# Expert tile table stored one record per tile, and the register loads on the SP and PE queues that read it

A Trainium2 kernel in raw Bass, reviewed for correctness before it was run.

## The reference

~~~python
import numpy as np
import jax
import jax.numpy as jnp
def _softmax(x, axis=-1):
    return jax.nn.softmax(x, axis=axis)
def _gelu(x):
    return jax.nn.gelu(x, approximate=True)
def _silu(x):
    return jax.nn.silu(x)
def _sigmoid(x):
    return jax.nn.sigmoid(x)
def _layernorm(x, axis=-1, eps=1e-05):
    m = jnp.mean(x, axis=axis, keepdims=True)
    v = jnp.var(x, axis=axis, keepdims=True)
    return (x - m) / jnp.sqrt(v + eps)
def _scatter_add(tgt, idx, src, axis=0):
    return tgt.at[idx].add(src)
def _segment_sum(src, seg, n):
    return jax.ops.segment_sum(src, seg, n)
kernel_name = 'mk_vit_tower_d1_tok_img1024_r4_3bfeac'
def setup_inputs(seed: int=0):
    np.random.seed(seed)
    _w = jnp.asarray
    def _rec_inputs():
        import jax
        import jax.numpy as jnp
        _rk = jax.random.key(seed)
        x = -7.10856e-05 + 0.999911 * jax.random.normal(jax.random.fold_in(_rk, 1), (16, 4, 128, 256), jnp.float32)
        return x
    x = _rec_inputs()
    def _L0_tok_setup():
        import jax, jax.numpy as jnp
        import numpy as np
        NUM_GROUPS = 4
        IN_CHANNELS = 128
        HIDDEN = IN_CHANNELS // 4
        key = jax.random.key(seed)
        ks = jax.random.split(key, 5)
        B, G, C, D = (32, NUM_GROUPS, IN_CHANNELS, 256)
        x = jax.random.normal(ks[0], (B, G, C, D), dtype=jnp.float32)
        w1 = jax.random.normal(ks[1], (HIDDEN, C), dtype=jnp.float32) / np.sqrt(C)
        b1 = jnp.zeros((HIDDEN,), dtype=jnp.float32)
        w2 = jax.random.normal(ks[2], (C * G, HIDDEN), dtype=jnp.float32) / np.sqrt(HIDDEN)
        b2 = jnp.zeros((C * G,), dtype=jnp.float32)
        return {'x': x, 'w1': w1, 'b1': b1, 'w2': w2, 'b2': b2}
    _L0_tok_all = _L0_tok_setup()
    _L0_tok_in = {k: v for k, v in _L0_tok_all.items() if k in ('w1', 'b1', 'w2', 'b2')}
    del _L0_tok_all
    def _L0_attn_setup():
        import jax, jax.numpy as jnp
        import numpy as np
        from math import sqrt
        NUM_HEADS = 16
        key = jax.random.key(seed)
        ks = jax.random.split(key, 5)
        B, S, H = (2, 512, 256)
        scale = 0.02
        return {'x': jax.random.normal(ks[0], (B, S, H), dtype=jnp.float32), 'W_qkv': jax.random.normal(ks[1], (3 * H, H), dtype=jnp.float32) * scale, 'b_qkv': jax.random.normal(ks[2], (3 * H,), dtype=jnp.float32) * scale, 'W_o': jax.random.normal(ks[3], (H, H), dtype=jnp.float32) * scale, 'b_o': jax.random.normal(ks[4], (H,), dtype=jnp.float32) * scale}
    _L0_attn_all = _L0_attn_setup()
    _L0_attn_in = {k: v for k, v in _L0_attn_all.items() if k in ('W_qkv', 'b_qkv', 'W_o', 'b_o')}
    del _L0_attn_all
    def _L0_ffn_setup():
        import jax, jax.numpy as jnp
        import numpy as np
        from jax import lax
        HIDDEN = 256
        INTER = 128
        E = 64
        K = 6
        G = 8
        TG = 4
        NSH = 2
        ISH = INTER * NSH
        def _moe_forward(hidden_states, gate_w, gate_bias, eg_w, eu_w, ed_w, sg_w, su_w, sd_w):
            B, S, H = hidden_states.shape
            x = hidden_states.reshape(-1, H)
            T = x.shape[0]
            shared = jax.nn.silu(x @ sg_w.T) * (x @ su_w.T) @ sd_w.T
            logits = x @ gate_w.T
            scores = jax.nn.sigmoid(logits) + gate_bias
            group_scores = scores.reshape(T, G, E // G).max(axis=-1)
            _, sel_groups = lax.top_k(group_scores, TG)
            group_mask = jnp.zeros((T, G), scores.dtype).at[jnp.arange(T)[:, None], sel_groups].set(1.0)
            mask = jnp.repeat(group_mask, E // G, axis=1)
            masked_scores = scores * mask
            topk_w, topk_i = lax.top_k(masked_scores, K)
            topk_w = topk_w / (topk_w.sum(axis=-1, keepdims=True) + 1e-08)
            comb = jnp.zeros((T, E), x.dtype).at[jnp.arange(T)[:, None], topk_i].add(topk_w)
            h = jax.nn.silu(jnp.einsum('th,eih->eti', x, eg_w)) * jnp.einsum('th,eih->eti', x, eu_w)
            routed = jnp.einsum('eti,ehi,te->th', h, ed_w, comb)
            return (shared + routed).reshape(B, S, H)
        key = jax.random.key(seed)
        ks = jax.random.split(key, 9)
        s = 0.02
        return {'hidden_states': jax.random.normal(ks[0], (1, 256, HIDDEN), jnp.float32), 'gate_w': jax.random.normal(ks[1], (E, HIDDEN), jnp.float32) * s, 'gate_bias': jnp.zeros((E,), jnp.float32), 'eg_w': jax.random.normal(ks[2], (E, INTER, HIDDEN), jnp.float32) * s, 'eu_w': jax.random.normal(ks[3], (E, INTER, HIDDEN), jnp.float32) * s, 'ed_w': jax.random.normal(ks[4], (E, HIDDEN, INTER), jnp.float32) * s, 'sg_w': jax.random.normal(ks[5], (ISH, HIDDEN), jnp.float32) * s, 'su_w': jax.random.normal(ks[6], (ISH, HIDDEN), jnp.float32) * s, 'sd_w': jax.random.normal(ks[7], (HIDDEN, ISH), jnp.float32) * s}
    _L0_ffn_all = _L0_ffn_setup()
    _L0_ffn_in = {k: v for k, v in _L0_ffn_all.items() if k in ('gate_w', 'gate_bias', 'eg_w', 'eu_w', 'ed_w', 'sg_w', 'su_w', 'sd_w')}
    del _L0_ffn_all
    return {'x': x, 'L0_tok_w1': _L0_tok_in['w1'], 'L0_tok_b1': _L0_tok_in['b1'], 'L0_tok_w2': _L0_tok_in['w2'], 'L0_tok_b2': _L0_tok_in['b2'], 'L0_attn_W_qkv': _L0_attn_in['W_qkv'], 'L0_attn_b_qkv': _L0_attn_in['b_qkv'], 'L0_attn_W_o': _L0_attn_in['W_o'], 'L0_attn_b_o': _L0_attn_in['b_o'], 'L0_ffn_gate_w': _L0_ffn_in['gate_w'], 'L0_ffn_gate_bias': _L0_ffn_in['gate_bias'], 'L0_ffn_eg_w': _L0_ffn_in['eg_w'], 'L0_ffn_eu_w': _L0_ffn_in['eu_w'], 'L0_ffn_ed_w': _L0_ffn_in['ed_w'], 'L0_ffn_sg_w': _L0_ffn_in['sg_w'], 'L0_ffn_su_w': _L0_ffn_in['su_w'], 'L0_ffn_sd_w': _L0_ffn_in['sd_w']}
def reference(x, L0_tok_w1, L0_tok_b1, L0_tok_w2, L0_tok_b2, L0_attn_W_qkv, L0_attn_b_qkv, L0_attn_W_o, L0_attn_b_o, L0_ffn_gate_w, L0_ffn_gate_bias, L0_ffn_eg_w, L0_ffn_eu_w, L0_ffn_ed_w, L0_ffn_sg_w, L0_ffn_su_w, L0_ffn_sd_w):
    import jax
    import jax.numpy as jnp
    def _L0_tok_ref(x, w1, b1, w2, b2):
        import jax, jax.numpy as jnp
        import numpy as np
        NUM_GROUPS = 4
        IN_CHANNELS = 128
        HIDDEN = IN_CHANNELS // 4
        B, G, C, D = x.shape
        w = x.sum(axis=1).mean(axis=2)
        h = jax.nn.gelu(w @ w1.T + b1)
        w = h @ w2.T + b2
        w = w.reshape(B, C, G).transpose(2, 0, 1)
        w = jax.nn.softmax(w, axis=0)
        out = jnp.einsum('bgcd,gbc->bcd', x, w)
        return out
    def _L0_attn_ref(x, W_qkv, b_qkv, W_o, b_o):
        import jax, jax.numpy as jnp
        import numpy as np
        from math import sqrt
        NUM_HEADS = 16
        B, S, H = x.shape
        nh = NUM_HEADS
        hd = H // nh
        qkv = x @ W_qkv.T + b_qkv
        Q, K, V = (qkv[..., :H], qkv[..., H:2 * H], qkv[..., 2 * H:])
        Q = Q.reshape(B, S, nh, hd)
        K = K.reshape(B, S, nh, hd)
        V = V.reshape(B, S, nh, hd)
        scores = jnp.einsum('bqhd,bkhd->bhqk', Q, K)
        causal = jnp.tril(jnp.ones((S, S), dtype=bool))
        scores = jnp.where(causal, scores, -jnp.inf)
        probs = jax.nn.softmax(scores / sqrt(hd), axis=-1)
        out = jnp.einsum('bkhd,bhqk->bqhd', V, probs)
        out = out.reshape(B, S, H)
        return out @ W_o.T + b_o
    def _L0_ffn_ref(hidden_states, gate_w, gate_bias, eg_w, eu_w, ed_w, sg_w, su_w, sd_w):
        import jax, jax.numpy as jnp
        import numpy as np
        from jax import lax
        HIDDEN = 256
        INTER = 128
        E = 64
        K = 6
        G = 8
        TG = 4
        NSH = 2
        ISH = INTER * NSH
        def _moe_forward(hidden_states, gate_w, gate_bias, eg_w, eu_w, ed_w, sg_w, su_w, sd_w):
            B, S, H = hidden_states.shape
            x = hidden_states.reshape(-1, H)
            T = x.shape[0]
            shared = jax.nn.silu(x @ sg_w.T) * (x @ su_w.T) @ sd_w.T
            logits = x @ gate_w.T
            scores = jax.nn.sigmoid(logits) + gate_bias
            group_scores = scores.reshape(T, G, E // G).max(axis=-1)
            _, sel_groups = lax.top_k(group_scores, TG)
            group_mask = jnp.zeros((T, G), scores.dtype).at[jnp.arange(T)[:, None], sel_groups].set(1.0)
            mask = jnp.repeat(group_mask, E // G, axis=1)
            masked_scores = scores * mask
            topk_w, topk_i = lax.top_k(masked_scores, K)
            topk_w = topk_w / (topk_w.sum(axis=-1, keepdims=True) + 1e-08)
            comb = jnp.zeros((T, E), x.dtype).at[jnp.arange(T)[:, None], topk_i].add(topk_w)
            h = jax.nn.silu(jnp.einsum('th,eih->eti', x, eg_w)) * jnp.einsum('th,eih->eti', x, eu_w)
            routed = jnp.einsum('eti,ehi,te->th', h, ed_w, comb)
            return (shared + routed).reshape(B, S, H)
        return _moe_forward(hidden_states, gate_w, gate_bias, eg_w, eu_w, ed_w, sg_w, su_w, sd_w)
    h = _L0_tok_ref(x, L0_tok_w1, L0_tok_b1, L0_tok_w2, L0_tok_b2)
    h = h + _L0_attn_ref(_layernorm(h, axis=-1), L0_attn_W_qkv, L0_attn_b_qkv, L0_attn_W_o, L0_attn_b_o)
    h = h + _L0_ffn_ref(_layernorm(h, axis=-1), L0_ffn_gate_w, L0_ffn_gate_bias, L0_ffn_eg_w, L0_ffn_eu_w, L0_ffn_ed_w, L0_ffn_sg_w, L0_ffn_su_w, L0_ffn_sd_w)
    return h
_drawn_inputs = setup_inputs
def setup_inputs(seed=0):
    import zlib
    import numpy as np
    out = dict(_drawn_inputs(seed))
    spreads = {'L0_tok_b1': (0.0, 0.1), 'L0_tok_b2': (0.0, 0.1), 'L0_ffn_gate_bias': (0.0, 0.787)}
    factors = {'L0_attn_b_qkv': 3.736,
     'L0_ffn_gate_w': 6.736,
     'L0_ffn_eg_w': 5.882,
     'L0_ffn_eu_w': 5.801,
     'L0_ffn_ed_w': 5.799,
     'L0_ffn_sg_w': 4.535,
     'L0_ffn_su_w': 4.487,
     'L0_ffn_sd_w': 4.494}
    for name, (base, spread) in spreads.items():
        noise = np.random.default_rng([zlib.crc32(name.encode()), seed]).standard_normal(out[name].shape)
        drawn = base * np.exp(spread * noise) if base else spread * noise
        out[name] = jnp.asarray(drawn.astype(out[name].dtype))
    for name, factor in factors.items():
        out[name] = (out[name] * factor).astype(out[name].dtype)
    return out
~~~

## The kernel before

This version passed the check below.

Parts that the change does not touch are left out, as marked.

~~~python
import concourse.bass as bass
from concourse import mybir
from contextlib import ExitStack
F32 = mybir.dt.float32
BF16 = mybir.dt.bfloat16
I32 = mybir.dt.int32
ALU = mybir.AluOpType
ACT = mybir.ActivationFunctionType
AX = mybir.AxisListType.X
P = 128
NB = 16
NG = 4
D = 256
KT = D // P
TOKENS = NB * P
HID = 32
HEADS, HD = 16, 16
GH = 4
NGRP = HEADS // GH
E, INTER, TOPK = 64, 128, 6
EG, TOPG = 8, 4
EPS = 1e-5
BIG = 3.0e38
NEG = -1.0e30
REGION = TOKENS + P
SLOTS = E * REGION
ROW = D + 2 * TOPK + 1
W_AT, S_AT, ID_AT = D, D + TOPK, D + 2 * TOPK
NTILES = (TOKENS * TOPK - E) // P + E
U = 8
NT = -(-NTILES // U) * U
RING = 8
NACC = 4
WCOLS = KT * 2 * INTER + D
_at = 0
C_AT = {}
for _name, _n in (("ident", P), ("causal", P), ("before", P), ("head", 8), ("ebase", E), ("ids", NB),
                  ("pad", ROW), ("upto", E), ("tile", NT), ("part", 1)):
    C_AT[_name] = (_at, _n)
    _at += _n
C_COLS = _at
def wait(eng, sem, n):
    if not isinstance(n, int) or n > 0:
        eng.wait_ge(sem, n)
def build(nc, x, w1t, b1, w2t, b2, wqkv, bqk, bv, wo, bo, gate, gbias, sgu, sd, wexp, const, out):
    ds = bass.ds
    slots_dram = nc.dram_tensor("slot_rows", (SLOTS + P, ROW), F32, kind="Internal").ap()
    acc_dram = [nc.dram_tensor(f"acc{a}", (TOKENS + P, D), F32, kind="Internal").ap() for a in range(NACC)]
    with ExitStack() as ctx:
        def sb(name, shape, dt=F32):
            return ctx.enter_context(nc.sbuf_tensor(name, shape, dt))
        def psum(name):
            return ctx.enter_context(nc.psum_tensor(name, [P, 512], F32))
        def sem(name):
            return ctx.enter_context(nc.semaphore(name))
        const_sb = sb("const_sb", [P, C_COLS])
        def c(name, rows=P):
            at, n = C_AT[name]
            return const_sb[0:rows, at:at + n]
        ident = c("ident")
        ident_b = sb("ident_b", [P, P], BF16)
# ... lines 62 to 111 left out
        row = sb("row", [P, 2, ROW])
        x2t = sb("x2t", [P, KT, P])
        gth = sb("gth", [P, E])
        score = sb("score", [P, E])
        gmx = sb("gmx", [P, EG + TOPG])
        gmx8 = sb("gmx8", [P, 8])
        gmr = sb("gmr", [P, EG + TOPG])
        gsel = sb("gsel", [P, EG])
        masked = sb("masked", [P, 2, E + 2])
        top8 = sb("top8", [P, 8])
        topr = sb("topr", [P, E + 2])
        tsum = sb("tsum", [P, 1])
        tinv = sb("tinv", [P, 2])
        sel_b = sb("sel_b", [P, 2, E], BF16)
        selsum = sb("selsum", [P, E], BF16)
        key0 = sb("key0", [P, E])
        key = sb("key", [P, E])
        key8 = sb("key8", [P, 8])
        wraw = sb("wraw", [P, TOPK])
        wjunk = sb("wjunk", [P, TOPK, E])
        slot_ix = sb("slot_ix", [P, 2, TOPK], I32)
        sth = sb("sth", [P, D])
        sga = sb("sga", [P, D])
        sh = sb("sh", [P, D])
        sht = sb("sht", [P, KT, P])
        acc_sb = sb("acc_sb", [P, 2, D])
        cnt_i = sb("cnt_i", [E, 2], I32)
        nt_f = sb("nt_f", [E, 3])
        nt_b = sb("nt_b", [E, 1], BF16)
        cum = sb("cum", [E, 1])
        past = sb("past", [E, NT])
        pad_ix = sb("pad_ix", [1, E], I32)
        tab = sb("tab", [1, 4, NT])
        tabf = sb("tabf", [1, 4, NT + 1])
        tab_i = sb("tab_i", [1, 4, NT], I32)
        rank_i = sb("rank_i", [1, NT], I32)
        myslot = sb("myslot", [P, NT])
        flat = x_sb[:].rearrange("p b g d -> p (b g d)")
        wring = flat[:, 0:RING * WCOLS].rearrange("p (r n) -> p r n", r=RING)
        xring = flat[:, RING * WCOLS:RING * WCOLS + U * ROW].rearrange("p (r n) -> p r n", r=U)
        xt = sb("xt", [P, 2, KT, P])
        silu = sb("silu", [P, 2, INTER])
        hm = sb("hm", [P, 2, INTER])
        ht = sb("ht", [P, 2, P])
        wtile = sb("wtile", [P, NACC, 1])
        wtj = sb("wtj", [P, NACC, TOPK])
        y = sb("y", [P, NACC, D])
        ps = [psum(f"ps{i}") for i in range(8)]
        psS, psT, psO, psA, psX, psC = ps[0:2], ps[2:4], ps[4], ps[5], ps[6], ps[7]
        s = {}
        def S(name):
            if name not in s:
                s[name] = sem(name)
            return s[name]
        weights_in = [S(f"weights_in{i}") for i in range(15)]
        const_in = S("const_in")
        x_in = [S(f"x_in{i}") for i in range(4)]
        for name in ("consts_ready", "zeros_ready", "sum_act", "sum_dve", "tok_chain", "tok_hid", "tok_tanh", "tok_h",
                     "tok_w", "tok_shift", "tok_exp", "tok_ready",
                     "a_chain", "ln1_done", "xn_transposed", "xnt_ready", "qk_done", "qk_ready", "kmask_ready",
                     "v_done", "v_ready",
                     "scores_done", "max_done", "shift_done", "exp_done", "prob_transposed", "probt_ready",
                     "pv_done", "ot_ready", "ot_turned", "c2_chain", "o_ready", "o_transposed", "ont_ready",
                     "proj_done", "c5_chain", "x2_ready", "x2_transposed", "x2t_ready", "gate_done", "gu_done",
                     "gate_tanh", "gu_tanh", "sh_chain", "sh_ready", "sh_transposed", "sht_ready", "shared_done",
                     "acc0_ready", "g_chain", "sel_ready", "pos_done", "key_read", "d_chain", "row_ready",
                     "t_chain", "t_count", "t_cum", "t_past", "t_rows", "t_rowf", "t_bcast", "tab_ready",
                     "pad_ready", "myslot_ready",
                     "xt_done", "xt_ready", "up_done", "silu_done", "h_ready", "h_turned", "ht_ready",
                     "down_done", "wt_done", "y_ready", "fin_ready"):
            S(name)
        scattered = [S(f"scattered{i}") for i in range(2)]
        acc0_in = [S(f"acc0_in{i}") for i in range(2)]
        acc_zero = S("acc_zero")
        padded = S("padded")
        w_in = [S(f"w_in{q}") for q in range(U)]
        xt_in = [S(f"xt_in{q}") for q in range(U)]
        added = [S(f"added{a}") for a in range(NACC)]
        fin_in = [S(f"fin_in{i}") for i in range(2)]
        fin_out = [S(f"fin_out{i}") for i in range(2)]
        CH = 4 * D
        NCH = TOKENS * D // P // CH
        fin_sb = flat.rearrange("p (i a n) -> p i a n", a=NACC, n=CH)
        block = ctx.enter_context(nc.Block())
        def image_loop(eng, step, first, last):
            for b in range(first, 4):
                step(b, b % 2)
            with eng.Fori(2, 7) as i:
                for par in range(2):
                    step(2 * i + par, par)
            for b in range(14, last + 1):
                step(b, b % 2)
        def has(b, lo=0, hi=NB - 1):
            return not isinstance(b, int) or lo <= b <= hi
        def tile_loop(eng, step, first, last):
            for t in range(first, U):
                step(0, t, t)
            with eng.Fori(1, NT // U - 1) as i:
                for q in range(U):
                    step(i, q, U * i + q)
            for t in range(NT - U, last + 1):
                step(NT // U - 1, t - (NT - U), t)
        @block.sync
        def _(sp):
            sp.dma_start(const_sb[:], const).then_inc(const_in, 16)
            sp.dma_start(w1_sb[:], w1t).then_inc(weights_in[0], 16)
            sp.dma_start(b1_sb[:], b1).then_inc(weights_in[1], 16)
            for j in range(4):
                sp.dma_start(x_sb[:, 4 * j:4 * j + 4, :, :].rearrange("p b g d -> p (b g) d"),
                             x[4 * j:4 * j + 4].rearrange("b g c d -> c (b g) d")).then_inc(x_in[j], 16)
            sp.dma_start(w2_sb[:], w2t).then_inc(weights_in[2], 16)
            sp.dma_start(b2_sb[:], b2).then_inc(weights_in[3], 16)
            sp.dma_start(wqkv_sb[:], wqkv).then_inc(weights_in[4], 16)
            sp.dma_start(bqk_sb[:], bqk).then_inc(weights_in[5], 16)
            sp.dma_start(bv_sb[:], bv.to_broadcast([P, D])).then_inc(weights_in[6], 16)
            sp.dma_start(wo_sb[:], wo).then_inc(weights_in[7], 16)
            sp.dma_start(bo_sb[:], bo.to_broadcast([P, D])).then_inc(weights_in[8], 16)
            sp.dma_start(gbias_sb[:], gbias.to_broadcast([P, E])).then_inc(weights_in[9], 16)
            sp.dma_start(gate_sb[:], gate).then_inc(weights_in[10], 16)
            sp.dma_start(sgu_sb[:], sgu).then_inc(weights_in[11], 16)
            sp.dma_start(sd_sb[:], sd).then_inc(weights_in[12], 16)
            sp.wait_ge(const_in, 16)
            sp.wait_ge(S("zeros_ready"), 1)
            for a in range(NACC):
                if a:
                    for j in range(4):
                        sp.dma_start(acc_dram[a][j * 512:(j + 1) * 512, :].rearrange("(p n) d -> p (n d)", p=P),
                                     zeros[:]).then_inc(acc_zero, 16)
                sp.dma_start(acc_dram[a][TOKENS:TOKENS + P, :], zeros[:, 0:D]).then_inc(acc_zero, 16)
            sp.dma_start(slots_dram[SLOTS:SLOTS + P, :], c("pad")).then_inc(acc_zero, 16)
            def store_acc0(b, par):
                d = b - 2
                if has(d):
                    sp.wait_ge(S("acc0_ready"), d + 1)
                    sp.dma_start(acc_dram[0][ds(d * P, P), :], acc_sb[:, par, :]).then_inc(acc0_in[par], 16)
            image_loop(sp, store_acc0, 0, NB + 1)
            sp.wait_ge(S("pad_ready"), 1)
            with sp.Fori(0, E) as e:
                at = sp.value_load(pad_ix[0:1, ds(e, 1)], min_val=0, max_val=SLOTS - P)
                sp.dma_start(slots_dram[ds(at, P), :], c("pad")).then_inc(padded, 16)
            sp.wait_ge(padded, 16 * E)
            sp.wait_ge(acc_zero, 16 * (NACC * 5 - 4 + 1))
            for par in range(2):
                sp.wait_ge(scattered[par], 16 * TOPK * NB // 2)
                sp.wait_ge(acc0_in[par], 16 * NB // 2)
            sp.wait_ge(S("tab_ready"), 4)
            def load_tile(i, q, t):
                wait(sp, S("down_done"), t - RING + 1)
                ex = sp.value_load(tab_i[0:1, 1, ds(t, 1)], min_val=0, max_val=E - 1)
                slot = sp.value_load(tab_i[0:1, 2, ds(t, 1)], min_val=0, max_val=RING - 1)
                fresh = sp.value_load(tab_i[0:1, 3, ds(t, 1)], min_val=0, max_val=1)
                sp.dma_start(wring[:, ds(slot, 1), :], wexp[ds(ex, 1)].rearrange("a p d -> p a d"),
                             cond=fresh).then_inc(w_in[q], 16)
                wait(sp, added[q % NACC], 16 * ((U * i + q - q % NACC) // NACC - 1) if isinstance(i, int)
                     else 16 * (2 * i + q // NACC - 1))
                at = sp.value_load(tab_i[0:1, 0, ds(t, 1)], min_val=0, max_val=SLOTS)
                sp.dma_start(xring[:, q, :], slots_dram[ds(at, P), :]).then_inc(xt_in[q], 16)
            tile_loop(sp, load_tile, 0, NT - 1)
            for a in range(NACC):
                sp.wait_ge(added[a], 16 * (NT // NACC))
            for j in range(NCH):
                for a in range(NACC):
                    sp.dma_start(fin_sb[:, j, a, :], acc_dram[a][j * 4 * P:(j + 1) * 4 * P, :].rearrange(
                        "(p n) d -> p (n d)", p=P)).then_inc(fin_in[j % 2], 16)
                if j:
                    sp.wait_ge(S("fin_ready"), j)
                    sp.dma_start(out[(j - 1) * 4 * P:j * 4 * P, :].rearrange("(p n) d -> p (n d)", p=P),
                                 fin_sb[:, j - 1, 0, :]).then_inc(fin_out[(j - 1) % 2], 16)
            sp.wait_ge(S("fin_ready"), NCH)
            sp.dma_start(out[(NCH - 1) * 4 * P:NCH * 4 * P, :].rearrange("(p n) d -> p (n d)", p=P),
                         fin_sb[:, NCH - 1, 0, :]).then_inc(fin_out[(NCH - 1) % 2], 16)
            for k in range(2):
                sp.wait_ge(fin_out[k], 16 * NCH // 2)
        @block.gpsimd
        def _(pool):
            nc.gpsimd.memset(zeros[:], 0.0).then_inc(S("zeros_ready"), 1)
            pool.wait_ge(const_in, 16)
            def step(b, par):
                d, a = b - 2, b + 1
                if has(d):
                    pool.wait_ge(S("row_ready"), d + 1)
                    pool.sem_inc(S("pool_step"), 1)
                    for k in range(TOPK):
                        nc.gpsimd.indirect_dma_start(
                            out=slots_dram, out_offset=bass.IndirectOffsetOnAxis(ap=slot_ix[:, par, k:k + 1], axis=0),
                            in_=row[:, par, :], in_offset=None).then_inc(scattered[par], 16)
                if has(a):
                    q = 1 - par
                    pool.wait_ge(S("qk_ready"), 4 * a + 4)
                    wait(pool, S("scores_done"), NGRP * (a - 1))
# ... lines 302 to 307 left out
            def add_tile(i, q, t):
# ... lines 309 to 313 left out
                nc.gpsimd.indirect_dma_start(
                    out=acc_dram[a],
                    out_offset=bass.IndirectOffsetOnAxis(ap=xring[:, q, ID_AT:ID_AT + 1].bitcast(I32), axis=0),
                    in_=y[:, a, :], in_offset=None, compute_op=ALU.add).then_inc(added[a], 16)
            tile_loop(pool, add_tile, 0, NT - 1)
        @block.scalar
# ... lines 320 to 415 left out
        def _(dve):
# ... lines 417 to 421 left out
            def start(chain):
                dve.sem_clear(S(chain))
                return [0]
            dve.wait_ge(const_in, 16)
            nc.vector.tensor_copy(ident_b[:], ident)
# ... lines 427 to 436 left out
            nc.vector.memset(nt_f[:, 0:1], 1.0)
            nc.vector.memset(tabf[:, 2, 0:1], -1.0)
            nc.vector.memset(vaug[:, :, :, HD:HD + 1], 1.0).then_inc(S("consts_ready"), 1)
            dve.wait_ge(weights_in[9], 16)
            link(nc.vector.tensor_scalar(gbias_half[:], gbias_sb[:], 0.5, None, ALU.add), "tok_chain", 0, tok)
            for j in range(4):
                dve.wait_ge(x_in[j], 16)
# ... lines 444 to 459 left out
            link(nc.vector.scalar_tensor_tensor(
                out=wtok[:], in0=psA[:, 0:NG * NB].rearrange("p (g b) -> p b g", g=NG), scalar=0.5,
                in1=b2_sb[:].unsqueeze(1).to_broadcast([P, NB, NG]), op0=ALU.mult, op1=ALU.add),
                "tok_chain", 0, tok)
            link(nc.vector.tensor_reduce(wsm[:, 0, :], wtok[:], axis=AX, op=ALU.max), "tok_chain", 0, tok)
            nc.vector.tensor_tensor(wshift[:], wtok[:], wsm[:, 0, :].unsqueeze(2).to_broadcast([P, NB, NG]),
                                    ALU.subtract).then_inc(S("tok_shift"), 1)
# ... lines 467 to 469 left out
            link(nc.vector.tensor_tensor(wtok[:], wexpd[:], wsm[:, 2, :].unsqueeze(2).to_broadcast([P, NB, NG]),
                                         ALU.mult), "tok_chain", 0, tok)
            def norm(free, src, dst, st, mv, rs, chain, base, n, done):
                link(nc.vector.bn_stats(st[:], src), chain, base, n)
                link(nc.vector.bn_aggr(mv[:], st[:]), chain, base, n)
                v, y, r, z = rs[:, 0:1], rs[:, 1:2], rs[:, 2:3], rs[:, 3:4]
                link(nc.vector.tensor_scalar(v, mv[:, 1:2], EPS, None, ALU.add), chain, base, n)
                link(nc.vector.tensor_single_scalar(z.bitcast(I32), v.bitcast(I32), 1, ALU.arith_shift_right),
                     chain, base, n)
                link(nc.vector.tensor_scalar(y.bitcast(I32), z.bitcast(I32), -1.0, float(0x5F3759DF), ALU.mult,
                                             ALU.add), chain, base, n)
                link(nc.vector.scalar_tensor_tensor(out=r, in0=y, scalar=v, in1=y, op0=ALU.mult, op1=ALU.mult),
# ... lines 482 to 490 left out
                free()
                nc.vector.tensor_scalar(dst, src, mv[:, 0:1], y, ALU.subtract, ALU.mult).then_inc(
                    S(done), 1)
            def mix_norm(a, q):
                n, base = start("a_chain"), 0
                hb = h_all[:, ds(a, 1), :].rearrange("p a d -> p (a d)")
                def xg(g):
                    return x_sb[:, ds(a, 1), g, :].rearrange("p a d -> p (a d)")
                def wg(g):
                    return wtok[:, ds(a, 1), g:g + 1].rearrange("p a d -> p (a d)")
                link(nc.vector.tensor_scalar(hb, xg(0), wg(0), None, ALU.mult), "a_chain", base, n)
                for g in range(1, NG):
                    link(nc.vector.scalar_tensor_tensor(out=hb, in0=xg(g), scalar=wg(g), in1=hb, op0=ALU.mult,
                                                        op1=ALU.add), "a_chain", base, n)
                norm(lambda: wait(dve, S("xn_transposed"), a - 1), hb, xn[:, q, :], st1, mv1, rs1, "a_chain", base, n, "ln1_done")
            def softmax_shift(b, g):
                n, sp = NGRP * b + g, g % 2
                s3 = psS[sp][:].rearrange("p (a k) -> p a k", a=GH)
                dve.wait_ge(S("scores_done"), n + 1)
                nc.vector.tensor_reduce(smax[:, sp, :], s3, axis=AX, op=ALU.max).then_inc(S("max_done"), 1)
                dve.wait_ge(S("max_done"), n + 1)
                wait(dve, S("exp_done"), n - 1)
# ... lines 513 to 530 left out
            def residual_norm(cc, q):
                n, base = start("c5_chain"), 0
                hb = h_all[:, ds(cc, 1), :].rearrange("p a d -> p (a d)")
                dve.wait_ge(S("proj_done"), cc + 1)
                link(nc.vector.tensor_tensor(proj[:], psC[:, D:2 * D], bo_sb[:], ALU.add), "c5_chain", base, n)
# ... lines 536 to 545 left out
            def route(cc, q):
# ... lines 547 to 552 left out
                lk(nc.vector.tensor_reduce(gmx[:, 0:EG], score[:].rearrange("p (g e) -> p g e", g=EG), axis=AX,
                                           op=ALU.max))
                lk(nc.vector.max(gmx8[:], gmx[:]))
                lk(nc.vector.match_replace(gmr[:], gmx8[:], gmx[:], -BIG))
                lk(nc.vector.tensor_scalar(gsel[:], gmr[:, 0:EG], -BIG, None, ALU.is_equal))
                mk = masked[:, q, :]
                lk(nc.vector.tensor_tensor(mk[:, 0:E].rearrange("p (g e) -> p g e", g=EG),
                                           score[:].rearrange("p (g e) -> p g e", g=EG),
                                           gsel[:].unsqueeze(2).to_broadcast([P, EG, EG]), ALU.mult))
                lk(nc.vector.max(top8[:], mk))
                lk(nc.vector.match_replace(topr[:], top8[:], mk, -BIG))
                lk(nc.vector.reduce_sum(tsum[:], top8[:, 2:8], axis=AX))
                lk(nc.vector.tensor_scalar(tsum[:], tsum[:], 1e-8, None, ALU.add))
                lk(nc.vector.reciprocal(tinv[:, q:q + 1], tsum[:]))
                lk(nc.vector.tensor_scalar(sel_b[:, q, :], topr[:, 0:E], -BIG, None, ALU.is_equal))
                nc.vector.tensor_copy(row[:, q, ID_AT:ID_AT + 1].bitcast(I32),
                                      c("ids")[:, ds(cc, 1)].bitcast(I32)).then_inc(S("sel_ready"), 1)
            def place(d, q):
                n, base = start("d_chain"), 0
# ... lines 572 to 577 left out
                lk(nc.vector.tensor_tensor(key[:], key0[:], sel_b[:, q, :], ALU.mult))
                lk(nc.vector.max(key8[:], key[:]))
                nc.vector.tensor_scalar(slot_ix[:, q, :], key8[:, 0:TOPK], 1.0, None, ALU.subtract)
                nc.vector.tensor_scalar(row[:, q, S_AT:S_AT + TOPK], key8[:, 0:TOPK], 1.0, None, ALU.subtract)
                for k in range(TOPK):
                    lk(nc.vector.scalar_tensor_tensor(
                        out=wjunk[:, k, :], in0=key[:], scalar=key8[:, k:k + 1], in1=masked[:, q, 0:E],
                        op0=ALU.is_equal, op1=ALU.mult, accum_out=wraw[:, k:k + 1]))
                nc.vector.tensor_scalar(row[:, q, W_AT:W_AT + TOPK], wraw[:], tinv[:, q:q + 1], None,
                                        ALU.mult).then_inc(S("row_ready"), 1)
            def acc0(d, q):
                dve.wait_ge(S("shared_done"), d + 1)
                wait(dve, acc0_in[q], 8 * (d - q))
                nc.vector.tensor_tensor(acc_sb[:, q, :], psC[:, D:2 * D],
                                        h_all[:, ds(d, 1), :].rearrange("p a d -> p (a d)"), ALU.add).then_inc(
                    S("acc0_ready"), 1)
            dve.wait_ge(weights_in[6], 16)
# ... lines 595 to 612 left out
                if has(b - 1):
                    residual_norm(b - 1, q)
                if has(b):
                    softmax_shift(b, 3)
                if has(b + 2):
                    mix_norm(b + 2, par)
                if has(b - 1):
                    shared_act(b - 1)
                    route(b - 1, q)
            image_loop(dve, step, -1, NB + 1)
            tn = [0]
            def lt(ins):
                link(ins, "t_chain", 0, tn)
            dve.wait_ge(S("t_count"), 1)
            lt(nc.vector.tensor_scalar(cnt_i[:, 0:1], psX[0:E, 0:1], float(P - 1), None, ALU.add))
            lt(nc.vector.tensor_single_scalar(cnt_i[:, 1:2], cnt_i[:, 0:1], 7, ALU.arith_shift_right))
            lt(nc.vector.tensor_copy(nt_f[:, 1:2], cnt_i[:, 1:2]))
            nc.vector.tensor_scalar(nt_f[:, 2:3], nt_f[:, 1:2], 0.0, None, ALU.is_gt)
            lt(nc.vector.scalar_tensor_tensor(out=tab[:, 0, 0:E], in0=psX[0:1, E:2 * E], scalar=-1.0,
                                              in1=c("ebase", 1), op0=ALU.add, op1=ALU.add))
            nc.vector.tensor_copy(pad_ix[:], tab[:, 0, 0:E]).then_inc(S("pad_ready"), 1)
            nc.vector.tensor_copy(nt_b[:], nt_f[:, 1:2]).then_inc(S("t_rows"), 1)
            dve.wait_ge(S("t_cum"), 1)
            lt(nc.vector.tensor_copy(cum[:], psX[0:E, 0:1]))
            nc.vector.tensor_scalar(past[:], c("tile", E), cum[:, 0:1], None, ALU.is_ge).then_inc(S("t_rows"), 1)
            dve.wait_ge(S("t_past"), 1)
            ex, before, rank = (psX[0:1, k * NT:(k + 1) * NT] for k in range(3))
            lt(nc.vector.tensor_tensor(tab[:, 1, :], c("tile", 1), before, ALU.subtract))
            lt(nc.vector.tensor_scalar(tab[:, 1, :], tab[:, 1, :], float(P), None, ALU.mult))
            lt(nc.vector.scalar_tensor_tensor(out=tab[:, 2, :], in0=ex, scalar=float(REGION), in1=tab[:, 1, :],
                                              op0=ALU.mult, op1=ALU.add))
            nc.vector.tensor_scalar(tab[:, 3, :], tab[:, 2, :], float(SLOTS), None, ALU.min).then_inc(
                S("t_rowf"), 1)
            dve.wait_ge(S("t_rowf"), 1)
            nc.vector.tensor_copy(tab_i[:, 0, :], tab[:, 3, :]).then_inc(S("tab_ready"), 1)
            nc.vector.tensor_scalar(tab_i[:, 1, :], ex, float(E - 1), None, ALU.min).then_inc(S("tab_ready"), 1)
            lt(nc.vector.tensor_copy(rank_i[:], rank))
            lt(nc.vector.tensor_copy(tabf[:, 2, 1:NT + 1], rank))
            nc.vector.tensor_single_scalar(tab_i[:, 2, :], rank_i[:], RING - 1, ALU.bitwise_and).then_inc(
                S("tab_ready"), 1)
            nc.vector.tensor_tensor(tab_i[:, 3, :], tabf[:, 2, 1:NT + 1], tabf[:, 2, 0:NT],
                                    ALU.not_equal).then_inc(S("tab_ready"), 1)
            dve.wait_ge(S("t_bcast"), 1)
            nc.vector.tensor_scalar(myslot[:], psC[:, 0:NT], c("part"), None, ALU.add).then_inc(
                S("myslot_ready"), 1)
            dve.wait_ge(S("myslot_ready"), 1)
            def tile_step(i, q, t):
                if has(t, 0, NT - 1):
                    dve.wait_ge(xt_in[q], 16 * i + 16)
                    wait(dve, S("y_ready"), t - NACC + 1)
                    nc.vector.scalar_tensor_tensor(
                        out=wtj[:, q % NACC, :], in0=xring[:, q, S_AT:S_AT + TOPK], scalar=myslot[:, ds(t, 1)],
                        in1=xring[:, q, W_AT:W_AT + TOPK], op0=ALU.is_equal, op1=ALU.mult,
                        accum_out=wtile[:, q % NACC, :]).then_inc(S("wt_done"), 1)
                    dve.wait_ge(S("silu_done"), t + 1)
                    wait(dve, S("h_turned"), t - 1)
                    nc.vector.tensor_tensor(hm[:, q % 2, :], silu[:, q % 2, :], psS[q % 2][:, INTER:2 * INTER],
                                            ALU.mult).then_inc(S("h_ready"), 1)
                v, a = t - 2, (q - 2) % NACC
                if has(v, 0, NT - 1):
                    dve.wait_ge(S("down_done"), t - 1)
                    dve.wait_ge(S("wt_done"), t - 1)
                    turn = (2 * i + (q - 2) // NACC)
                    wait(dve, added[a], 16 * turn)
                    nc.vector.tensor_scalar(y[:, a, :], ps[6 + q % 2][:, 0:D], wtile[:, a, :], None,
                                            ALU.mult).then_inc(S("y_ready"), 1)
            tile_loop(dve, tile_step, 0, NT + 1)
            fch = [0]
            for j in range(NCH):
                dve.wait_ge(fin_in[j % 2], 16 * NACC * (j // 2 + 1))
                nc.vector.tensor_tensor(fin_sb[:, j, 0, :], fin_sb[:, j, 0, :], fin_sb[:, j, 1, :], ALU.add)
                link(nc.vector.tensor_tensor(fin_sb[:, j, 2, :], fin_sb[:, j, 2, :], fin_sb[:, j, 3, :], ALU.add),
                     "t_chain", tn[0], fch)
                nc.vector.tensor_tensor(fin_sb[:, j, 0, :], fin_sb[:, j, 0, :], fin_sb[:, j, 2, :],
                                        ALU.add).then_inc(S("fin_ready"), 1)
        @block.tensor
        def _(pe):
            def mm(*a, **k):
                return nc.tensor.matmul(*a, **k)
            def both(dst, lhs, rhs):
                for k in range(KT):
                    last = mm(dst, lhs(k), rhs(k), start=k == 0, stop=k == KT - 1)
                return last
            pe.wait_ge(weights_in[0], 16)
            pe.wait_ge(S("sum_act"), NB // 2)
# ... lines 698 to 707 left out
            def step(b, par):
# ... lines 709 to 724 left out
                def pv(g):
# ... lines 726 to 732 left out
                    last.then_inc(S("pv_done"), 1)
                def two(dst, src, done):
                    for k in range(KT):
                        last = nc.tensor.transpose(dst[:, k * P:(k + 1) * P], src[:, k * P:(k + 1) * P], ident)
                    last.then_inc(S(done), 1)
                if has(b):
# ... lines 739 to 798 left out
                    pe.wait_ge(S("x2t_ready"), cc + 1)
                    both(psX[:, 0:E], lambda k: x2t[:, k, :], lambda k: gate_sb[:, k, :]).then_inc(
                        S("gate_done"), 1)
                    both(psC[:], lambda k: x2t[:, k, :], lambda k: sgu_sb[:, k, :]).then_inc(S("gu_done"), 1)
                if has(b):
                    pv(3)
            image_loop(pe, step, -1, NB + 1)
            pe.wait_ge(S("row_ready"), NB)
            mm(psX[0:E, 0:1], selsum[:], ones_b[:, 0:1], start=True, stop=True)
            mm(psX[0:1, E:2 * E], ones_b[:, 0:1], selsum[:], start=True, stop=True).then_inc(S("t_count"), 1)
            pe.wait_ge(S("t_rows"), 1)
            mm(psX[0:E, 0:1], upto_b[:], nt_b[:], start=True, stop=True).then_inc(S("t_cum"), 1)
            pe.wait_ge(S("t_rows"), 2)
            for k in range(3):
                last = mm(psX[0:1, k * NT:(k + 1) * NT], nt_f[:, k:k + 1], past[:], start=True, stop=True)
            last.then_inc(S("t_past"), 1)
            pe.wait_ge(S("t_rowf"), 1)
            mm(psC[:, 0:NT], ones_f[0:1, :], tab[:, 3, :], start=True, stop=True).then_inc(S("t_bcast"), 1)
            pe.wait_ge(S("tab_ready"), 4)
            pe.wait_ge(S("myslot_ready"), 1)
            def tile_step(i, q, t):
                u = t + 1
                if has(u, 0, NT - 1):
                    uq = (q + 1) % U
                    turn = i if q < U - 1 else i + 1
                    if isinstance(i, int) and t == -1:
                        turn = 0
                    pe.wait_ge(xt_in[uq], 16 * turn + 16)
                    wait(pe, S("xt_ready"), u - 1)
                    for k in range(KT):
                        last = nc.tensor.transpose(psT[uq % 2][:, k * P:(k + 1) * P],
                                                   xring[:, uq, k * P:(k + 1) * P], ident)
                    last.then_inc(S("xt_done"), 1)
                if has(t, 0, NT - 1):
                    slot = pe.value_load(tab_i[0:1, 2, ds(t, 1)], min_val=0, max_val=RING - 1)
                    pe.wait_ge(S("xt_ready"), t + 1)
                    pe.wait_ge(w_in[q], 16 * i + 16)
                    wait(pe, S("h_ready"), t - 1)
                    both(psS[q % 2][:, 0:2 * INTER], lambda k: xt[:, q % 2, k, :],
                         lambda k: wring[:, ds(slot, 1), k * 2 * INTER:(k + 1) * 2 * INTER]).then_inc(
                        S("up_done"), 1)
                v = t - 1
                if has(v, 0, NT - 1):
                    vq = (q - 1) % 2
                    pe.wait_ge(S("h_ready"), v + 1)
                    wait(pe, S("ht_ready"), v - 1)
                    nc.tensor.transpose(ps[4 + vq][:, 0:P], hm[:, vq, :], ident).then_inc(S("h_turned"), 1)
                v = t - 2
                if has(v, 0, NT - 1):
                    vq = q % 2
                    slot = pe.value_load(tab_i[0:1, 2, ds(v, 1)], min_val=0, max_val=RING - 1)
                    pe.wait_ge(S("ht_ready"), v + 1)
                    wait(pe, S("y_ready"), v - 1)
                    mm(ps[6 + vq][:, 0:D], ht[:, vq, :], wring[:, ds(slot, 1), KT * 2 * INTER:WCOLS],
                       start=True, stop=True).then_inc(S("down_done"), 1)
            tile_loop(pe, tile_step, -1, NT + 1)
_ARGS = ("x", "w1t", "b1", "w2t", "b2", "wqkv", "bqk", "bv", "wo", "bo", "gate", "gbias", "sgu", "sd", "wexp",
         "const")
def kernel(x, L0_tok_w1, L0_tok_b1, L0_tok_w2, L0_tok_b2, L0_attn_W_qkv, L0_attn_b_qkv, L0_attn_W_o, L0_attn_b_o,
           L0_ffn_gate_w, L0_ffn_gate_bias, L0_ffn_eg_w, L0_ffn_eu_w, L0_ffn_ed_w, L0_ffn_sg_w, L0_ffn_su_w,
           L0_ffn_sd_w):
    import numpy as np
    import concourse.bacc as bacc
    from concourse.bass_utils import run_bass_kernel_spmd
    def rows(w):
        w = np.asarray(w)
        return np.ascontiguousarray(w.T.reshape(KT, P, w.shape[0]).transpose(1, 0, 2))
    const = np.zeros((P, C_COLS), np.float32)
    def put(name, v):
        at, n = C_AT[name]
        const[:, at:at + n] = v
    p = np.arange(P)
    put("ident", np.eye(P))
    put("causal", np.where(p[None, :] > p[:, None], NEG, 0.0))
    put("before", p[:, None] < p[None, :])
    put("head", p[:, None] // HD == np.arange(8)[None, :])
    put("ebase", np.arange(E)[None, :] * REGION + 1)
    put("ids", (np.arange(NB)[None, :] * P + p[:, None]).astype(np.int32).view(np.float32))
    pad = np.zeros((P, ROW), np.float32)
    pad[:, S_AT:S_AT + TOPK] = -1.0
    pad[:, ID_AT] = (TOKENS + p).astype(np.int32).view(np.float32)
    put("pad", pad)
    put("upto", p[:, None] <= np.arange(E)[None, :])
    put("tile", np.arange(NT)[None, :])
    put("part", p[:, None])
    eg, eu, ed = (np.asarray(w) for w in (L0_ffn_eg_w, L0_ffn_eu_w, L0_ffn_ed_w))
    up = np.stack([eg, eu], 1).reshape(E, 2 * INTER, KT, P).transpose(0, 3, 2, 1).reshape(E, P, KT * 2 * INTER)
    wexp = np.ascontiguousarray(np.concatenate([up, ed.transpose(0, 2, 1)], 2))
    bqkv = np.asarray(L0_attn_b_qkv)
    arrays = dict(
        x=np.asarray(x), w1t=np.ascontiguousarray(np.asarray(L0_tok_w1).T), b1=np.asarray(L0_tok_b1)[:, None],
        w2t=np.ascontiguousarray(np.asarray(L0_tok_w2).reshape(P, NG, HID).transpose(2, 1, 0)),
        b2=np.asarray(L0_tok_b2).reshape(P, NG), wqkv=rows(L0_attn_W_qkv),
        bqk=np.ascontiguousarray(bqkv[:2 * D].reshape(4, P).T), bv=bqkv[2 * D:][None, :], wo=rows(L0_attn_W_o),
        bo=np.asarray(L0_attn_b_o)[None, :], gate=rows(L0_ffn_gate_w), gbias=np.asarray(L0_ffn_gate_bias)[None, :],
        sgu=rows(np.concatenate([np.asarray(L0_ffn_sg_w), np.asarray(L0_ffn_su_w)], 0)), sd=rows(L0_ffn_sd_w),
        wexp=wexp, const=const)
    arrays = {k: np.ascontiguousarray(v) for k, v in arrays.items()}
    nc = bacc.Bacc("TRN2", target_bir_lowering=False, num_devices=1)
    aps = [nc.dram_tensor(n, arrays[n].shape, mybir.dt.from_np(arrays[n].dtype), kind="ExternalInput").ap()
           for n in _ARGS]
    out = nc.dram_tensor("out", (TOKENS, D), F32, kind="ExternalOutput").ap()
    build(nc, *aps, out)
    r = run_bass_kernel_spmd(nc, [arrays], core_ids=[0])
    return np.asarray(r.results[0]["out"]).reshape(NB, P, D)
~~~

## The change

The per-tile table `tab_i` goes from four rows of `NT` entries to `NT` records of four words: row address, ring slot, expert and fresh flag. The SP queue can then fetch everything a tile needs with one multi-value load, and the PE queue reads only its slot word. A helper `loaded` issues the load without run-time bounds instructions and gives each value its own range, because the table's construction already bounds every entry. The aim is less sequencer time per tile in the expert loop.

~~~diff
--- before.py
+++ after.py
@@ -6,8 +6,9 @@
 I32 = mybir.dt.int32
 ALU = mybir.AluOpType
 ACT = mybir.ActivationFunctionType
 AX = mybir.AxisListType.X
+SP, PE = mybir.EngineType.SP, mybir.EngineType.PE
 P = 128
 NB = 16
 NG = 4
 D = 256
@@ -142,9 +143,9 @@
         past = sb("past", [E, NT])
         pad_ix = sb("pad_ix", [1, E], I32)
         tab = sb("tab", [1, 4, NT])
         tabf = sb("tabf", [1, 4, NT + 1])
-        tab_i = sb("tab_i", [1, 4, NT], I32)
+        tab_i = sb("tab_i", [1, NT, 4], I32)
         rank_i = sb("rank_i", [1, NT], I32)
         myslot = sb("myslot", [P, NT])
         flat = x_sb[:].rearrange("p b g d -> p (b g d)")
         wring = flat[:, 0:RING * WCOLS].rearrange("p (r n) -> p r n", r=RING)
@@ -210,8 +211,14 @@
                 for q in range(U):
                     step(i, q, U * i + q)
             for t in range(NT - U, last + 1):
                 step(NT // U - 1, t - (NT - U), t)
+        def loaded(src, engine, most):
+            why = "the table's making bounds it for any counts"
+            _, vals = nc.values_load_multi_w_load_instructions(src, engines=[engine], min_val=0, max_val=max(most),
+                                                               skip_runtime_bounds_check_because=why)
+            return [nc.s_assert_within(v, 0, m, skip_runtime_bounds_check_because=why)
+                    for v, m in zip(vals, most)]
         @block.sync
         def _(sp):
             sp.dma_start(const_sb[:], const).then_inc(const_in, 16)
             sp.dma_start(w1_sb[:], w1t).then_inc(weights_in[0], 16)
@@ -246,9 +253,9 @@
                     sp.dma_start(acc_dram[0][ds(d * P, P), :], acc_sb[:, par, :]).then_inc(acc0_in[par], 16)
             image_loop(sp, store_acc0, 0, NB + 1)
             sp.wait_ge(S("pad_ready"), 1)
             with sp.Fori(0, E) as e:
-                at = sp.value_load(pad_ix[0:1, ds(e, 1)], min_val=0, max_val=SLOTS - P)
+                at, = loaded(pad_ix[0:1, ds(e, 1)], SP, (SLOTS - P,))
                 sp.dma_start(slots_dram[ds(at, P), :], c("pad")).then_inc(padded, 16)
             sp.wait_ge(padded, 16 * E)
             sp.wait_ge(acc_zero, 16 * (NACC * 5 - 4 + 1))
             for par in range(2):
@@ -256,16 +263,14 @@
                 sp.wait_ge(acc0_in[par], 16 * NB // 2)
             sp.wait_ge(S("tab_ready"), 4)
             def load_tile(i, q, t):
                 wait(sp, S("down_done"), t - RING + 1)
-                ex = sp.value_load(tab_i[0:1, 1, ds(t, 1)], min_val=0, max_val=E - 1)
-                slot = sp.value_load(tab_i[0:1, 2, ds(t, 1)], min_val=0, max_val=RING - 1)
-                fresh = sp.value_load(tab_i[0:1, 3, ds(t, 1)], min_val=0, max_val=1)
+                at, slot, ex, fresh = loaded(tab_i[0:1, ds(t, 1), :].rearrange("p a b -> p (a b)"), SP,
+                                             (SLOTS, RING - 1, E - 1, 1))
                 sp.dma_start(wring[:, ds(slot, 1), :], wexp[ds(ex, 1)].rearrange("a p d -> p a d"),
                              cond=fresh).then_inc(w_in[q], 16)
                 wait(sp, added[q % NACC], 16 * ((U * i + q - q % NACC) // NACC - 1) if isinstance(i, int)
                      else 16 * (2 * i + q // NACC - 1))
-                at = sp.value_load(tab_i[0:1, 0, ds(t, 1)], min_val=0, max_val=SLOTS)
                 sp.dma_start(xring[:, q, :], slots_dram[ds(at, P), :]).then_inc(xt_in[q], 16)
             tile_loop(sp, load_tile, 0, NT - 1)
             for a in range(NACC):
                 sp.wait_ge(added[a], 16 * (NT // NACC))
@@ -643,15 +648,15 @@
                                               op0=ALU.mult, op1=ALU.add))
             nc.vector.tensor_scalar(tab[:, 3, :], tab[:, 2, :], float(SLOTS), None, ALU.min).then_inc(
                 S("t_rowf"), 1)
             dve.wait_ge(S("t_rowf"), 1)
-            nc.vector.tensor_copy(tab_i[:, 0, :], tab[:, 3, :]).then_inc(S("tab_ready"), 1)
-            nc.vector.tensor_scalar(tab_i[:, 1, :], ex, float(E - 1), None, ALU.min).then_inc(S("tab_ready"), 1)
+            nc.vector.tensor_copy(tab_i[:, :, 0], tab[:, 3, :]).then_inc(S("tab_ready"), 1)
+            nc.vector.tensor_scalar(tab_i[:, :, 2], ex, float(E - 1), None, ALU.min).then_inc(S("tab_ready"), 1)
             lt(nc.vector.tensor_copy(rank_i[:], rank))
             lt(nc.vector.tensor_copy(tabf[:, 2, 1:NT + 1], rank))
-            nc.vector.tensor_single_scalar(tab_i[:, 2, :], rank_i[:], RING - 1, ALU.bitwise_and).then_inc(
+            nc.vector.tensor_single_scalar(tab_i[:, :, 1], rank_i[:], RING - 1, ALU.bitwise_and).then_inc(
                 S("tab_ready"), 1)
-            nc.vector.tensor_tensor(tab_i[:, 3, :], tabf[:, 2, 1:NT + 1], tabf[:, 2, 0:NT],
+            nc.vector.tensor_tensor(tab_i[:, :, 3], tabf[:, 2, 1:NT + 1], tabf[:, 2, 0:NT],
                                     ALU.not_equal).then_inc(S("tab_ready"), 1)
             dve.wait_ge(S("t_bcast"), 1)
             nc.vector.tensor_scalar(myslot[:], psC[:, 0:NT], c("part"), None, ALU.add).then_inc(
                 S("myslot_ready"), 1)
@@ -829,9 +834,9 @@
                         last = nc.tensor.transpose(psT[uq % 2][:, k * P:(k + 1) * P],
                                                    xring[:, uq, k * P:(k + 1) * P], ident)
                     last.then_inc(S("xt_done"), 1)
                 if has(t, 0, NT - 1):
-                    slot = pe.value_load(tab_i[0:1, 2, ds(t, 1)], min_val=0, max_val=RING - 1)
+                    slot, = loaded(tab_i[0:1, ds(t, 1), 1:2].rearrange("p a b -> p (a b)"), PE, (RING - 1,))
                     pe.wait_ge(S("xt_ready"), t + 1)
                     pe.wait_ge(w_in[q], 16 * i + 16)
                     wait(pe, S("h_ready"), t - 1)
                     both(psS[q % 2][:, 0:2 * INTER], lambda k: xt[:, q % 2, k, :],
@@ -845,9 +850,9 @@
                     nc.tensor.transpose(ps[4 + vq][:, 0:P], hm[:, vq, :], ident).then_inc(S("h_turned"), 1)
                 v = t - 2
                 if has(v, 0, NT - 1):
                     vq = q % 2
-                    slot = pe.value_load(tab_i[0:1, 2, ds(v, 1)], min_val=0, max_val=RING - 1)
+                    slot, = loaded(tab_i[0:1, ds(v, 1), 1:2].rearrange("p a b -> p (a b)"), PE, (RING - 1,))
                     pe.wait_ge(S("ht_ready"), v + 1)
                     wait(pe, S("y_ready"), v - 1)
                     mm(ps[6 + vq][:, 0:D], ht[:, vq, :], wring[:, ds(slot, 1), KT * 2 * INTER:WCOLS],
                        start=True, stop=True).then_inc(S("down_done"), 1)
~~~

## The check

The check is the build for the chip, then a run in the instruction-level simulator with its race detector on. The run must end, and the outputs must be finite and agree with the reference within bounds. The ways it can end:

A. it passes
B. a data race: two accesses to the same memory (SBUF, PSUM or DRAM) that nothing orders, a PSUM bank conflict among them
C. a semaphore race: a wait that different increments can meet, or an increment or clear that is not ordered with a wait and can change what the wait sees
D. deadlock or hang: instructions wait on each other for ever, whether the build finds the cycle, the simulator stops, or the run times out
E. NaN or inf turns up in an output or on the way
F. wrong values: finite, but they differ from the reference by more than the check allows
G. a read of memory that was never written or still holds another tile's data, or an access out of bounds
H. the build refuses the kernel: no space, an operand or instruction that the hardware rules do not allow, or a check of the builder such as low-precision accumulation
I. the chip stops the program with an error

## The review, before the run

**Column order.** This is the likeliest silent fault.
- The vector engine writes `tab_i[:, :, 0]` from `tab[:, 3, :]` (address), `[:, :, 2]` from `ex`, `[:, :, 1]` from `rank_i` and 7, and `[:, :, 3]` from the not-equal test.
- SP unpacks `at, slot, ex, fresh` with limits `(SLOTS, RING - 1, E - 1, 1)`, so columns 0, 1, 2, 3 agree.
- Both PE loads take `1:2`, the slot. No `tab_i[..., k, :]` reader in the old layout is left in the code shown.

**Ranges.** The run-time checks are gone, so the bounds must hold by construction.
- `at` is clamped with `min` to `SLOTS` = 64 * 2176 = 139264. `slots_dram` has `SLOTS + P` rows, so `ds(at, P)` fits.
- `ex` is clamped to 63, slot is masked by 7, and fresh is 0 or 1.
- The largest `pad_ix` is 63 * 2176 + 2048 = 139136 = `SLOTS - P`, exactly the stated limit.
- The shared load range is `max(most)`. `s_assert_within` then narrows each value before `ds` or `cond` uses it.

**Ordering of the table.**
- The four writes carry four `tab_ready` increments, and SP and PE both wait for 4 before any tile load. Nothing rewrites `tab_i` afterwards.
- Moving the `at` load ahead of the `added` wait is therefore harmless. The DMA that reads `slots_dram` into `xring` still follows that wait.
- The overwrite of a `wring` slot is still guarded by `wait(sp, S("down_done"), t - RING + 1)`.

**Interleaved writes.** Successive vector writes to `tab_i` have no wait between every pair and now cover interleaved words with step 4. Their byte sets are disjoint, so there is no true conflict. A detector working with bounding intervals could object, which leaves a small risk.

**Table inputs.** `rank_i` and `tabf` are written under `lt(...)` before their readers. `tab[:, 3, :]` is covered by `t_rowf`. `tabf[:, 2, 0:1]` keeps its -1 initialisation. The interleaved records are complete for all 160 tiles, so no unwritten word is loaded.

**Shapes.**
- `tab_i[0:1, ds(t, 1), :].rearrange("p a b -> p (a b)")` gives `[1, 4]` contiguous words.
- The PE form merges two size-one dimensions with steps 4 and 1. `wtok[:, ds(a, 1), g:g + 1].rearrange(...)` already does the same in the passing version.
- The vector outputs stay `[1, NT]`, as their inputs are. A 4-byte element at any word offset meets the alignment rule of the Trainium skill's "SBUF — State Buffer".

**Loop trips.** `tile_loop` runs tiles 0–7, then 18 dynamic trips of 8 (`Fori(1, 19)`), then 152–159. Offsets become `4 * t + c`. `t`, and `v = t - 2` on PE, are used exactly as before. No increment or wait count changed: `w_in`, `xt_in`, `added` and `padded` keep their totals.

**Registers.** SP now holds `at` across the first DMA and the `added` wait, so four values are live instead of three. PE holds one slot at a time. That is modest, provided allocation follows liveness as it did for the earlier loads.

**Builder calls.** The place that deserves the least trust is `loaded`. It depends on the multi-load accepting `engines=[...]` and `skip_runtime_bounds_check_because`, on `s_assert_within` taking the same keyword, and on the engine enum names. It must also emit into the current engine's loop body. Other `nc.<engine>` calls inside `Fori` show that insertion follows the current body. A mismatch would stop the build, and the code shown does not exclude that.

**Numerics.** The values and their conversion to int32 are unchanged. 139264 is exact in fp32.

Chances: A 81%, B 4%, C 1%, D 2%, E 0.5%, F 2%, G 1.5%, H 7.5%, I 0.5%.

Forecast: A

## The result

The version passed the check.

## Which parts matter

Each of these was run through the same check:

- the change without its part at lines 647 to 653 (from `nc.vector.tensor_copy(tab_i[:, 0, :], tab[:, 3, :]).then_inc(S("tab_re`) of the kernel before: was refused by the build ("AssertionError: tensor_copy free size mismatch: AP[0] has 4 elements per partition, AP[1] has 160 elements per partition /   line 906, in kernel: build(nc, *aps, out) /   line 420, in build: @block.vector")

## Why

The change holds because the writers, the readers and the limits of the table were moved together, and the waits and increments around them were kept.

**Column agreement.** The vector engine writes the address to `tab_i[:, :, 0]`, the slot to `tab_i[:, :, 1]`, the expert to `tab_i[:, :, 2]` and the fresh flag to `tab_i[:, :, 3]`. SP unpacks `at, slot, ex, fresh` from one record, in that order. PE takes `1:2`, the slot, in both places. The expert and slot changed places relative to the old rows 1 and 2, so a reader that kept the old order would have taken an expert number up to 63 as a ring slot. Shapes would still match, so no shape check would speak. That slip was not run.

**Half a migration.** The variant that kept the old writes on the new declaration was refused: "tensor_copy free size mismatch: AP[0] has 4 elements per partition, AP[1] has 160 elements per partition". `NT` is 160, because `NTILES` is 159 and is rounded up to a multiple of 8, and a record has 4 words. The stale row form selects one record where the source has 160 entries. This slip fails at the build and never becomes a wrong value.

**Order of table and loads.** The four writes each carry one `tab_ready` increment. SP waits with `sp.wait_ge(S("tab_ready"), 4)` and PE with `pe.wait_ge(S("tab_ready"), 4)` before any tile load. In the code shown nothing writes `tab_i` afterwards. SP may therefore read `at` before its `added` wait. The DMA that overwrites `xring[:, q, :]` still stands after that wait, and the ring overwrite still follows `wait(sp, S("down_done"), t - RING + 1)`. The four interleaved writes touch different words of each record, and the race detector raised no objection in the passing run.

**Ranges.** The loads skip run-time bounds checks, so the arithmetic must bound them.
- `at` is clamped from above to `SLOTS` = 139264, and `slots_dram` has `SLOTS + P` rows, so a read of `P` rows just fits. No clamp holds it at zero from below; that follows from `before`, which sums the tiles of experts already past and so is at most `t`.
- The slot is masked with 7 and the expert clamped to 63. The flag comes from a comparison.
- `pad_ix` is at most 63 * 2176 + 2048 = 139136, which equals `SLOTS - P`.

The single load uses `max(most)` as its limit, and `s_assert_within` then gives each value its own. What the builder would do without that narrowing was not run.

**What the evidence does not settle.** Only the vector writes were left out in a run. The new declaration, the helper and the SP and PE readers were not tried separately. The pass shows that the multi-value load is accepted on SP and PE inside the loops, but not which instructions it emits. No timing is shown, so the gain in sequencer time is not established.

## On a chip

The simulator pass leaves open whether the strided table writes and multi-value loads cost or save time on a chip, and nothing shown measures it. The Trainium skill's "SBUF — State Buffer" says that the element alignment of a start address held in a register is not checked by the ISA assert or the compiler back end; that is a statement about alignment, not about bounds. With the run-time checks skipped, the bounds rest on the arithmetic that makes the table and `pad_ix`: the clamps, the mask, the comparison and the expert and tile counts.

## The review in hindsight

The forecast was right. The deciding step was matching columns 0 to 3 between the four vector writes, the SP tuple and the PE slice `1:2`, and then working the limits through to 139264 and 139136. The observation that nothing rewrites `tab_i` after `tab_ready` reaches 4 closed the question of the earlier `at` load.

The review placed its largest doubt, letter H, in the signature and placement of the calls in `loaded`. Its argument there was by analogy: "Other `nc.<engine>` calls inside `Fori` show that insertion follows the current body". The helper's load is called on `nc` with an `engines` list, so the analogy did not prove the point; the run did. The review said so much itself when it called this the least trusted place.

It noted that the vector outputs "stay `[1, NT]`" and called column order the likeliest silent fault, but did not name the loud slip beside it. With 160 tiles against 4 words, the stale `tensor_copy` is refused by the build, as the run with the part left out showed, whereas swapped columns have equal shapes.

## What to carry to other kernels

When a table's layout is transposed, list every writer and reader with its column number and compare the lists. A writer left in the old form was refused here because the two dimensions differ, 160 against 4; do not count on that where they are equal. When run-time bounds checks are skipped, compute the smallest and the largest value each register can hold from the arithmetic, clamps and masks, check the smallest against zero, and add the slice length to the largest before comparing it with the buffer.
